# A change to a kernel

A Trainium2 kernel in raw Bass. Each change is traced through the code before it is run; then its result is given, and at the end why.

## The inputs

The reference program's inputs, by name, type and shape:

~~~text
x: float32 [32, 56, 56, 256]
L0_conv_dw_kernel: float32 [3, 3, 1, 256]
L0_conv_dw_bias: float32 [256]
L0_conv_pw_kernel: float32 [1, 1, 256, 256]
L0_conv_pw_bias: float32 [256]
L0_conv_gamma: float32 [256]
L0_conv_beta: float32 [256]
L0_conv_moving_mean: float32 [256]
L0_conv_moving_var: float32 [256]
L1_conv_w1: float32 [512, 512]
L1_conv_b1: float32 [512]
L1_conv_w2: float32 [512]
L1_conv_b2: float32 []
L1_conv_w_y: float32 [256]
~~~

## The kernel

This version passes the check below.

~~~python
import numpy as np
from contextlib import ExitStack
import concourse.bass as bass
from concourse import mybir
B, H, W, C = 32, 56, 56, 256
HID = 512
P = 128
CK = C // P
EPS = 1e-3
NB = 16
HALVES = B // NB
WI = P // NB
T = W // WI
COLS = W * NB
PADX = 2
RROW = (W + 2 * PADX) * NB
DROW = (W + 2) * NB
NROW = (W + 1) * NB
ROWS = HALVES * H
PAIRS = ROWS // 2
HPAIRS = H // 2
R_SLOTS, D_SLOTS, X_SLOTS, U_SLOTS, N_SLOTS = 6, 6, 2, 3, 2
XO_SLOTS, EO_SLOTS = 4, 4
PART_TILES = (4, 3)
CONV_AT = 0
ROW_AT = 21
HID_LAG = 6
FIRST_TICK = -20
TILES1 = ROWS * T
LAST_TICK = TILES1 - 1 + ROW_AT + HID_LAG + 3
CONV_TAPS = [(0, 0), (0, 1), (0, 2), (1, 0), (1, 2), (2, 0), (2, 1), (2, 2)]
RINGS = H // 2
Q = P // B
GROUPS = RINGS // Q
LEVELS = 8 * RINGS
STAGE_LEVELS = LEVELS // GROUPS
TILES = 1 + sum(STAGE_LEVELS * (GROUPS - s) for s in range(GROUPS))
WRAP_LEVEL = 6
PAD = 7
WIN = 7
HIST = PAD + LEVELS + 1
OUT_OF_RANGE = B * H * W
PRE_SLOTS, XT_SLOTS, OUT_SLOTS, BANKS, AHEAD = 6, 8, 4, 6, 4
X_BEHIND = 4
V_ROWS = 4
def ring_point(r, i):
    if i < 0 or i >= max(1, 8 * r):
        return None
    if r == 0:
        return H // 2, W // 2
    e, k = divmod(i, 2 * r)
    y, x = ((-r, -r + k), (-r + k, r), (r, r - k), (r - k, -r))[e]
    y, x = y + H // 2, x + W // 2
    return (y, x) if 0 <= y < H and 0 <= x < W else None
def live(level):
    return GROUPS - level // STAGE_LEVELS
def ring_of(g, q):
    return RINGS - Q + 1 - Q * g + q
def tile_sequence():
    seq = [(0, GROUPS)]
    for level in range(LEVELS):
        seq += [(level, g) for g in range(live(level) - 1, -1, -1)]
    return seq
SEQ = tile_sequence()
TILE_AT = {at: c for c, at in enumerate(SEQ)}
def held(c):
    level, g = SEQ[c]
    qs = [q for q in range(Q) if ring_of(g, q) >= 0 and ring_point(ring_of(g, q), level) is not None]
    assert qs and qs == list(range(qs[0], qs[-1] + 1))
    return qs[0], qs[-1] + 1
def groups_of(part, level):
    n = live(level)
    return (n // 2, n) if part == 0 else (0, n // 2)
def part_of(level, g):
    return 0 if g >= live(level) // 2 else 1
def coef_layout():
    at_in, at_own, o_in, o_own = {}, {}, 0, 0
    for level in range(LEVELS - 1):
        for part in range(2):
            g0, g1 = groups_of(part, level + 1)
            if g1 > g0:
                at_in[part, level], at_own[part, level] = o_in, o_own
                o_in += (g1 - g0 + 1) * WIN
                o_own += g1 - g0
    return at_in, at_own, o_in, o_own
AT_IN, AT_OWN, N_IN, N_OWN = coef_layout()
def wrap_of(level):
    r = (level + 2) // 8
    assert 8 * r == level + 2
    q = (r - 1) % Q
    g = (RINGS - Q + 1 + q - r) // Q
    assert ring_of(g, q) == r and g == live(level) - 1 and live(level + 1) == live(level)
    return g, q
def shape_tables():
    where = {ring_point(r, i): (r, i) for r in range(RINGS + 1) for i in range(max(1, 8 * r))
             if ring_point(r, i) is not None}
    assert len(where) == H * W
    img = np.arange(B)
    at_group = {ring_of(g, q): (g, q) for g in range(GROUPS + 1) for q in range(Q)}
    store_row = np.full((P, TILES), OUT_OF_RANGE, np.int32)
    for c, (level, g) in enumerate(SEQ):
        for q in range(*held(c)):
            y, x = ring_point(ring_of(g, q), level)
            store_row[B * q:B * (q + 1), c] = (img * H + y) * W + x
    wave_row = np.zeros((P, TILES1), np.int32)
    for h in range(HALVES):
        for y in range(H):
            for w in range(W):
                r, i = where[y, w]
                g, q = at_group[r]
                t, wl = divmod(w, WI)
                b16 = np.arange(NB)
                wave_row[wl * NB + b16, (h * H + y) * T + t] = TILE_AT[i, g] * P + q * B + 2 * b16 + h
    assert len(np.unique(wave_row)) == wave_row.size
    coef_in = np.zeros((P, N_IN), np.float32)
    coef_own = np.zeros((P, N_OWN), np.float32)
    wrap = np.zeros((P, 2, LEVELS // 8), np.float32)
    for level in range(LEVELS - 1):
        t = level + 1
        for r in range(1, RINGS + 1):
            if ring_point(r, t) is None:
                continue
            g, q = at_group[r]
            part = part_of(t, g)
            g0 = groups_of(part, t)[0]
            y, x = ring_point(r, t)
            near = [where[p] for p in ((y - 1, x), (y + 1, x), (y, x - 1), (y, x + 1)) if p in where]
            for r2, i2 in [p for p in near if p < (r, t)]:
                g2, q2 = at_group[r2]
                rows = slice(B * q2, B * (q2 + 1))
                if t == 8 * r - 1 and i2 == 0:
                    assert level % 8 == WRAP_LEVEL and wrap_of(level) == (g, q)
                    wrap[rows, 0 if r2 == r else 1, level // 8] = 1.0 / len(near)
                    continue
                d = t - i2
                if r2 == r:
                    assert d == 1
                    coef_own[rows, AT_OWN[part, level] + g - g0] = 1.0 / len(near)
                else:
                    assert r2 == r - 1 and 1 <= d <= WIN and g2 - g == (q == 0)
                    coef_in[rows, AT_IN[part, level] + (g2 - g0) * WIN + WIN - d] = 1.0 / len(near)
    part_i = np.arange(P)
    sel = np.zeros((P, V_ROWS + 2), np.float32)
    for i in range(V_ROWS):
        sel[:, i] = ((part_i < 3 * B) & (part_i % B == i)) | (part_i == 3 * B) | (part_i == 3 * B + 1)
    sel[:, V_ROWS] = part_i == 3 * B
    sel[:, V_ROWS + 1] = part_i == 3 * B + 1
    shift = np.zeros((P, 2, P), np.float32)
    shift[part_i[:P - B], 0, part_i[:P - B] + B] = 1.0
    shift[part_i[P - B:], 1, part_i[P - B:] - (P - B)] = 1.0
    return store_row, wave_row, coef_in, coef_own, wrap, sel, shift
TABLES = ("store_row", "wave_row", "coef_in", "coef_own", "wrap", "sel", "shift")
def pair_ops(k):
    return CK * len([ky for ky, kx in CONV_TAPS if 0 <= k % HPAIRS + ky - 1 < HPAIRS])
CONV_BEFORE = [sum(pair_ops(m) for m in range(k)) for k in range(PAIRS + 1)]
def conv_done_for(k_last):
    return CONV_BEFORE[k_last + 1]
def top_taps_done(k):
    return CONV_BEFORE[k] + (3 * CK if k % HPAIRS else 0)
def relu_needed(k, ky):
    return 2 * CK * (k + ky)
def row_at_tick(tick):
    R, n = divmod(tick - ROW_AT, T)
    return (R, n) if 0 <= R < ROWS else (None, n)
def build(nc, x, dwk, dwb, pwk, pwb, gamma, beta, mmean, mvar, w1, b1, w2, b2, wy,
          store_row, wave_row, coef_in, coef_own, wrap, sel, shift, s_pre, s_x, out):
    f32, f32r = mybir.dt.float32, mybir.dt.float32r
    bf16, i32 = mybir.dt.bfloat16, mybir.dt.int32
    ALU = mybir.AluOpType
    ACT = mybir.ActivationFunctionType
    AX = mybir.AxisListType
    ctx = ExitStack()
    with ctx:
        def sb(name, shape, dt=f32):
            return ctx.enter_context(nc.sbuf_tensor(name, shape, dt))
        def sem(name):
            return ctx.enter_context(nc.semaphore(name))
        relu_rows = sb("relu_rows", [P, R_SLOTS, CK, RROW])
        dw_rows = sb("dw_rows", [P, D_SLOTS, CK, DROW])
        near = sb("near", [P, N_SLOTS, CK, NROW])
        u_hi = sb("u_hi", [P, U_SLOTS, 2 * CK, HID], f32r)
        u_lo = sb("u_lo", [P, U_SLOTS, 2 * CK, HID], f32r)
        x_tok = sb("x_tok", [P, X_SLOTS, T * C])
        w_hi = sb("w_hi", [P, 2 * CK, HID], f32r)
        w_lo = sb("w_lo", [P, 2 * CK, HID], f32r)
        pw = sb("pw", [P, CK, C])
        ident = sb("ident", [P, P])
        xo = sb("xo", [P, XO_SLOTS, C])
        eo = sb("eo", [P, EO_SLOTS, HID])
        wave_idx = sb("wave_idx", [P, TILES1], i32)
        taps = sb("taps", [P, CK, 9])
        dwb_c = sb("dwb_c", [P, CK])
        bias_rows = sb("bias_rows", [P, C], bf16)
        pick = sb("pick", [P, P], bf16)
        v_rows = sb("v_rows", [P, HID])
        sel_sb = sb("sel_sb", [P, V_ROWS + 2])
        b2_col = sb("b2_col", [P, 1])
        psum = ctx.enter_context(nc.psum_tensor("psum", [P, 8, 512], f32))
        x_ps = psum[:, 0:2 * CK, :].rearrange("p (c a) n -> p c (a n)", c=CK)
        class Region:
            def __init__(self, flat, size):
                self.flat, self.size, self.at = flat, size, 0
            def take(self, size):
                a = self.flat[:, self.at:self.at + size]
                self.at += size
                assert self.at <= self.size
                return a
        in_relu = Region(relu_rows[:, :, :, :].rearrange("p a b c -> p (a b c)"), R_SLOTS * CK * RROW)
        coef_in_sb = in_relu.take(N_IN)
        coef_own_sb = in_relu.take(N_OWN)
        wrap_sb = in_relu.take(2 * (LEVELS // 8)).rearrange("p (k n) -> p k n", k=2)
        in_near = Region(near[:, :, :, :].rearrange("p a b c -> p (a b c)"), N_SLOTS * CK * NROW)
        hist = in_near.take((GROUPS + 1) * HIST).rearrange("p (g n) -> p g n", g=GROUPS + 1)
        shift_sb = in_near.take(2 * P).rearrange("p (k n) -> p k n", k=2)
        win = [in_near.take((GROUPS + 1) * WIN).rearrange("p (g n) -> p g n", n=WIN) for _ in range(2)]
        own = [in_near.take(3 * B) for _ in range(2)]
        inner = [in_near.take(3 * B + 1) for _ in range(2)]
        in_dw = Region(dw_rows[:, :, :, :].rearrange("p a b c -> p (a b c)"), D_SLOTS * CK * DROW)
        pre_t = in_dw.take(PRE_SLOTS * HID).rearrange("p (k n) -> p k n", k=PRE_SLOTS)
        x_t = in_dw.take(XT_SLOTS * C).rearrange("p (k n) -> p k n", k=XT_SLOTS)
        o_t = in_dw.take(OUT_SLOTS * C).rearrange("p (k n) -> p k n", k=OUT_SLOTS)
        store_idx = in_dw.take(TILES).bitcast(i32)
        w2_row = in_dw.take(HID)
        wy_row = in_dw.take(C)
        in_uhi = Region(u_hi[:, :, :, :].rearrange("p a b c -> p (a b c)"), U_SLOTS * 2 * CK * HID)
        v_sel = in_uhi.take(V_ROWS * HID).rearrange("p (k n) -> p k n", k=V_ROWS)
        s_rows = in_uhi.take(2 * P).rearrange("p (k n) -> p k n", k=2)
        su = Region(relu_rows[:, :, :, :].rearrange("p a b c -> p (a b c)"), R_SLOTS * CK * RROW)
        gam, bet, mme, mva, pwb_r, inv, cst, t0, t1 = (su.take(C) for _ in range(9))
        w1a = su.take(CK * HID).rearrange("p (k n) -> p k n", k=CK)
        w1b = su.take(CK * HID).rearrange("p (k n) -> p k n", k=CK)
        pw_t = su.take(CK * C).rearrange("p (k n) -> p k n", k=CK)
        cst_b = su.take(CK * P).rearrange("p (k n) -> p k n", k=CK)
        wy_b = su.take(CK * P).rearrange("p (k n) -> p k n", k=CK)
        wy_s = su.take(C)
        b1_r = su.take(HID)
        brow, brow2 = su.take(C), su.take(C)
        be = su.take(HID)
        tmp_r = u_hi[:, 0, 0:2, :]
        x_in = [sem(f"x_in{i}") for i in range(X_SLOTS)]
        wts_in = sem("wts_in")
        setup_pe, setup_v, setup_a, setup_p = sem("setup_pe"), sem("setup_v"), sem("setup_a"), sem("setup_p")
        x_transposed = sem("x_transposed")
        row_ready = sem("row_ready")
        centre_ready = sem("centre_ready")
        conv_step = sem("conv_step")
        near_step = sem("near_step")
        hi_ready = sem("hi_ready")
        lo_ready = sem("lo_ready")
        xp_ready = sem("xp_ready")
        xp_copied = sem("xp_copied")
        hid_ready = sem("hid_ready")
        hid_copied = sem("hid_copied")
        x_stored = [sem(f"x_stored{i}") for i in range(XO_SLOTS)]
        e_stored = [sem(f"e_stored{i}") for i in range(EO_SLOTS)]
        tabs_in = sem("tabs_in")
        rows_in = sem("rows_in")
        cleared = sem("cleared")
        pre_clear = sem("pre_clear")
        v_ready = sem("v_ready")
        pre_in = [sem(f"pre_in{i}") for i in range(PRE_SLOTS)]
        xt_in = [sem(f"xt_in{i}") for i in range(XT_SLOTS)]
        passed = sem("passed")
        pre_ready = sem("pre_ready")
        th_ready = sem("th_ready")
        y_ready = sem("y_ready")
        win_ready = sem("win_ready")
        in_ready = sem("in_ready")
        own_ready = sem("own_ready")
        s_turned = sem("s_turned")
        hi_row = sem("hi_row")
        s_ready = sem("s_ready")
        out_ready = sem("out_ready")
        tile_out = [sem(f"tile_out{i}") for i in range(OUT_SLOTS)]
        x_v = x.rearrange("b h (w t) c -> h b w (t c)", t=T)
        out_rows = out.rearrange("b h w c -> (b h w) c")
        def pair_rows(ring, k, c, col):
            return ring[:, 2 * (k % 3):2 * (k % 3) + 2, c, col:col + COLS]
        def near_slot(h, y):
            return near[:, (h * (H + 1) + y + 1) % N_SLOTS, :, :]
        def near_sum(R):
            return near_slot(R // H, R % H - 1)[:, :, NB:NB + COLS]
        def part_cols(part):
            a = sum(PART_TILES[:part]) * P
            return a, PART_TILES[part] * P
        block = ctx.enter_context(nc.Block())
        @block.sync
        def _(sp):
            bc = lambda a, n: a.partition_broadcast(P)
            loads = [
                (gam, bc(gamma, C)), (bet, bc(beta, C)), (mme, bc(mmean, C)), (mva, bc(mvar, C)),
                (pwb_r, bc(pwb, C)), (wy_s, bc(wy, C)), (b1_r, bc(b1, HID)), (b2_col[:, :], bc(b2, 1)),
                (pw[:, :, :], pwk.rearrange("a b (k p) n -> p (a b k) n", p=P)),
                (w1a, w1[0:C, :].rearrange("(k p) n -> p k n", p=P)),
                (w1b, w1[C:2 * C, :].rearrange("(k p) n -> p k n", p=P)),
                (wave_idx[:, :], wave_row), (sel_sb[:, :], sel),
            ]
            for dst, src in loads:
                sp.dma_start(dst, src).then_inc(wts_in, 16)
            for k in range(CK):
                sp.dma_start(taps[:, k, :], dwk.rearrange("a b o (k p) -> k p (a b o)", p=P)[k],
                             allow_slow_non_contiguous=True).then_inc(wts_in, 16)
            sp.dma_start(dwb_c[:, :], dwb.rearrange("(k p) -> p k", p=P),
                         allow_slow_non_contiguous=True).then_inc(wts_in, 16)
            for R in range(ROWS):
                if R >= X_SLOTS:
                    sp.wait_ge(x_transposed, CK * (R - X_SLOTS + 1))
                sp.dma_start(x_tok[:, R % X_SLOTS, :],
                             x_v[R % H, R // H:B:HALVES, :, :]).then_inc(x_in[R % X_SLOTS], 16)
            sp.wait_ge(conv_step, CONV_BEFORE[PAIRS])
            sp.dma_start(coef_in_sb, coef_in).then_inc(tabs_in, 16)
            sp.dma_start(coef_own_sb, coef_own).then_inc(tabs_in, 16)
            sp.dma_start(wrap_sb, wrap).then_inc(tabs_in, 16)
            sp.wait_ge(lo_ready, 4 * ROWS)
            sp.dma_start(shift_sb, shift).then_inc(tabs_in, 16)
            sp.wait_ge(xp_ready, TILES1)
            sp.dma_start(store_idx, store_row).then_inc(rows_in, 16)
            sp.dma_start(w2_row, w2.partition_broadcast(P)).then_inc(rows_in, 16)
            sp.dma_start(wy_row, wy.partition_broadcast(P)).then_inc(rows_in, 16)
            for i in range(XO_SLOTS):
                sp.wait_ge(x_stored[i], 16 * (TILES1 // XO_SLOTS))
            for i in range(EO_SLOTS):
                sp.wait_ge(e_stored[i], 16 * (TILES1 // EO_SLOTS))
            sp.wait_ge(pre_clear, 1)
            for n in range(TILES + X_BEHIND):
                c = n
                if c < TILES:
                    q0, q1 = held(c)
                    if c >= PRE_SLOTS:
                        sp.wait_ge(passed, c - PRE_SLOTS + 1)
                    sp.dma_start(pre_t[B * q0:B * q1, c % PRE_SLOTS, :],
                                 s_pre[c * P + B * q0:c * P + B * q1, :]).then_inc(pre_in[c % PRE_SLOTS], 16)
                c = n - X_BEHIND
                if c >= 0:
                    q0, q1 = held(c)
                    if c >= XT_SLOTS:
                        sp.wait_ge(out_ready, c - XT_SLOTS + 1)
                    sp.dma_start(x_t[B * q0:B * q1, c % XT_SLOTS, :],
                                 s_x[c * P + B * q0:c * P + B * q1, :]).then_inc(xt_in[c % XT_SLOTS], 16)
        @block.gpsimd
        def _(pool):
            pool.memset(ident[:, :], 0.0).then_inc(setup_p, 1)
            pool.memset(pick[:, :], 0.0)
            pool.memset(bias_rows[:, :], 0.0)
            pool.memset(dw_rows[:, :, :, :], 0.0).then_inc(setup_p, 1)
            pool.wait_ge(setup_p, 2)
            pool.affine_select(out=ident[:, :], in_=ident[:, :], compare_op=ALU.not_equal, fill=1.0,
                               base=0, pattern=[[-1, P]], channel_multiplier=1).then_inc(setup_p, 1)
            pool.wait_ge(setup_v, SETUP_V)
            pool.memset(relu_rows[:, :, :, :], 0.0).then_inc(setup_p, 1)
            for tick in range(FIRST_TICK, LAST_TICK + 1):
                n = tick - ROW_AT - 2
                if 0 <= n < TILES1:
                    pool.wait_ge(xp_copied, n + 1)
                    pool.indirect_dma_start(s_x, bass.IndirectOffsetOnAxis(wave_idx[:, n:n + 1], 0),
                                            xo[:, n % XO_SLOTS, :], None, bounds_check=TILES * P - 1,
                                            oob_is_err=False).then_inc(x_stored[n % XO_SLOTS], 16)
                n = tick - ROW_AT - HID_LAG - 2
                if 0 <= n < TILES1:
                    pool.wait_ge(hid_copied, n + 1)
                    pool.indirect_dma_start(s_pre, bass.IndirectOffsetOnAxis(wave_idx[:, n:n + 1], 0),
                                            eo[:, n % EO_SLOTS, :], None, bounds_check=TILES * P - 1,
                                            oob_is_err=False).then_inc(e_stored[n % EO_SLOTS], 16)
            pool.wait_ge(lo_ready, 4 * ROWS)
            pool.memset(hist, 0.0)
            for part in range(2):
                pool.memset(own[part], 0.0)
                last = pool.memset(inner[part], 0.0)
            last.then_inc(cleared, 1)
            pool.wait_ge(rows_in, 48)
            for c in range(TILES):
                pool.wait_ge(out_ready, c + 1)
                pool.indirect_dma_start(out_rows, bass.IndirectOffsetOnAxis(store_idx[:, c:c + 1], 0),
                                        o_t[:, c % OUT_SLOTS, :], None, bounds_check=OUT_OF_RANGE - 1,
                                        oob_is_err=False).then_inc(tile_out[c % OUT_SLOTS], 16)
            for i in range(OUT_SLOTS):
                pool.wait_ge(tile_out[i], 16 * len(range(i, TILES, OUT_SLOTS)))
        @block.scalar
        def _(act):
            act.wait_ge(setup_v, 1)
            act.activation(t1, t0, ACT.Sqrt).then_inc(setup_a, 1)
            act.wait_ge(setup_p, 4)
            for tick in range(FIRST_TICK, LAST_TICK + 1):
                n = tick - ROW_AT - HID_LAG - 1
                if 0 <= n < TILES1:
                    act.wait_ge(hid_ready, n + 1)
                    if n >= EO_SLOTS:
                        act.wait_ge(e_stored[n % EO_SLOTS], 16 * (n // EO_SLOTS))
                    act.activation(eo[:, n % EO_SLOTS, :], psum[:, 4 + n % 2, :], ACT.Copy).then_inc(hid_copied, 1)
                n = tick - ROW_AT - 1
                if 0 <= n < TILES1:
                    act.wait_ge(xp_ready, n + 1)
                    if n >= XO_SLOTS:
                        act.wait_ge(x_stored[n % XO_SLOTS], 16 * (n // XO_SLOTS))
                    act.activation(xo[:, n % XO_SLOTS, :], psum[:, 6 + n % 2, 0:C], ACT.Copy).then_inc(xp_copied, 1)
                R, n = row_at_tick(tick)
                if R is not None and n in (0, 3, 4, 5):
                    part, second = divmod((0, None, None, 1, 2, 3)[n], 2)
                    a, size = part_cols(part)
                    slot = (2 * R + part) % U_SLOTS
                    if second:
                        act.wait_ge(near_step, NEAR_DONE[R])
                        src = near_sum(R)[:, :, a:a + size]
                    else:
                        act.wait_ge(conv_step, conv_done_for(R // 2))
                        src = dw_rows[:, R % D_SLOTS, :, NB + a:NB + a + size]
                        back = 2 * R + part - U_SLOTS
                        if back >= 0:
                            act.wait_ge(hid_ready, back // 2 * T + (T if back % 2 else PART_TILES[0]))
                            act.wait_ge(lo_ready, 2 * back + 2)
                    act.activation(u_hi[:, slot, CK * second:CK * second + CK, 0:size], src,
                                   ACT.Copy).then_inc(hi_ready, 1)
                k, n = divmod(tick + 6, 2 * T)
                if n in (0, 2) and 0 <= k < PAIRS:
                    c = n // 2
                    act.wait_ge(row_ready, 2 * CK * (k + 1))
                    if k >= 3 and c == 0:
                        act.wait_ge(xp_ready, 2 * T * (k - 2))
                        act.wait_ge(lo_ready, 4 * 2 * (k - 2))
                    act.activation(pair_rows(dw_rows, k, c, NB), pair_rows(relu_rows, k, c, PADX * NB),
                                   ACT.Identity, bias=dwb_c[:, c:c + 1],
                                   scale=taps[:, c, 4:5]).then_inc(centre_ready, 1)
                r, n = divmod(tick + 19, T)
                if n in (0, 3) and 0 <= r < ROWS:
                    c = n // 3
                    act.wait_ge(x_transposed, CK * r + c + 1)
                    if r >= R_SLOTS and r % 2 == 0 and c == 0:
                        act.wait_ge(conv_step, top_taps_done(r // 2 - 2))
                    act.activation(relu_rows[:, r % R_SLOTS, c, PADX * NB:PADX * NB + COLS].rearrange(
                                       "p (w t b) -> p t b w", t=T, b=NB),
                                   x_ps[:, c, 0:COLS].rearrange("p (t b w) -> p t b w", b=NB, w=WI),
                                   ACT.Relu).then_inc(row_ready, 1)
            act.wait_ge(hid_ready, TILES1)
            for i in range(V_ROWS):
                last = act.activation(v_sel[:, i, :], v_rows[:, :], ACT.Copy, scale=sel_sb[:, i:i + 1])
            last.then_inc(v_ready, 1)
            for c in range(TILES):
                act.wait_ge(pre_ready, c + 1)
                act.activation(psum[:, c % BANKS, :], psum[:, c % BANKS, :], ACT.Tanh).then_inc(th_ready, 1)
                for part, level in HIGH_ROWS_AT.get(c, ()):
                    n = S_COUNT[part, level]
                    act.wait_ge(s_turned, n)
                    act.activation(s_rows[0:96, part, :], psum[0:96, BANKS + part, 0:P], ACT.Copy).then_inc(hi_row, 1)
        @block.vector
        def _(dve):
            done = [0]
            def link(ins):
                done[0] += 1
                ins.then_inc(setup_v, 1)
                dve.wait_ge(setup_v, done[0])
            dve.wait_ge(wts_in, 16 * N_W)
            link(dve.tensor_scalar(t0, mva, EPS, None, ALU.add))
            dve.wait_ge(setup_a, 1)
            link(dve.reciprocal(inv, t1))
            link(dve.tensor_tensor(inv, inv, t0, ALU.mult))
            link(dve.tensor_tensor(t1, t1, inv, ALU.add))
            link(dve.tensor_scalar(t1, t1, 0.5, None, ALU.mult))
            link(dve.reciprocal(inv, t1))
            link(dve.tensor_tensor(inv, inv, gam, ALU.mult))
            for k in range(CK):
                link(dve.tensor_tensor(pw[:, k, :], pw[:, k, :], inv, ALU.mult))
            link(dve.tensor_tensor(cst, pwb_r, mme, ALU.subtract))
            link(dve.tensor_tensor(cst, cst, inv, ALU.mult))
            link(dve.tensor_tensor(cst, cst, bet, ALU.add))
            dve.wait_ge(setup_p, 3)
            for p in (0, 32, 64):
                link(dve.memset(pick[p:p + 1, :], 1.0))
            assert done[0] == SETUP_CST
            dve.wait_ge(setup_pe, 1)
            link(dve.tensor_copy(pw_t[:, 0, :], psum[:, 1, 0:C]))
            link(dve.tensor_copy(pw_t[:, 1, :], psum[:, 1, C:2 * C]))
            link(dve.tensor_copy(cst_b, psum[:, 2, 0:C].rearrange("p (k n) -> p k n", k=CK)))
            link(dve.tensor_copy(wy_b, psum[:, 2, C:2 * C].rearrange("p (k n) -> p k n", k=CK)))
            assert done[0] == SETUP_T
            dve.wait_ge(setup_pe, 2)
            for k in range(CK):
                link(dve.tensor_copy(w_hi[:, k, :], psum[:, 2 + k, :]))
                link(dve.tensor_tensor(w_lo[:, k, :], psum[:, 2 + k, :], w_hi[:, k, :].bitcast(f32), ALU.subtract))
            for k in range(CK):
                link(dve.tensor_scalar(be, psum[:, 4 + k, :], 0.25, None, ALU.mult))
                link(dve.tensor_copy(w_hi[:, CK + k, :], be))
                link(dve.tensor_tensor(w_lo[:, CK + k, :], be, w_hi[:, CK + k, :].bitcast(f32), ALU.subtract))
            dve.wait_ge(setup_pe, 3)
            link(dve.tensor_tensor(be, b1_r, psum[:, 7, :], ALU.add))
            link(dve.tensor_copy(tmp_r[:, 0, :], psum[:, 6, :]))
            link(dve.tensor_copy(tmp_r[:, 1, :], be))
            v_hi, b_hi = tmp_r[:, 0, :].bitcast(f32), tmp_r[:, 1, :].bitcast(f32)
            for p in (0, 64):
                link(dve.tensor_copy(v_rows[p:p + 32, :], v_hi[p:p + 32, :]))
            link(dve.tensor_tensor(v_rows[32:64, :], psum[32:64, 6, :], v_hi[32:64, :], ALU.subtract))
            link(dve.tensor_tensor(be, be, b_hi, ALU.subtract))
            link(dve.tensor_scalar(v_rows[96:128, :], b_hi[96:128, :], sel_sb[96:128, V_ROWS:V_ROWS + 1],
                                   None, ALU.mult))
            link(dve.scalar_tensor_tensor(out=v_rows[96:128, :], in0=be[96:128, :],
                                          scalar=sel_sb[96:128, V_ROWS + 1:V_ROWS + 2], in1=v_rows[96:128, :],
                                          op0=ALU.mult, op1=ALU.add))
            link(dve.tensor_copy(brow, cst))
            for i, p in enumerate((0, 32, 64)):
                link(dve.tensor_copy(bias_rows[p:p + 1, :], brow[p:p + 1, :]))
                if i < 2:
                    for p2 in (0, 32, 64)[i + 1:]:
                        link(dve.tensor_copy(bias_rows[p2:p2 + 1, :], brow[p2:p2 + 1, :]))
                        link(dve.tensor_tensor(brow2[p2:p2 + 1, :], brow[p2:p2 + 1, :],
                                               bias_rows[p2:p2 + 1, :], ALU.subtract))
                        link(dve.tensor_copy(brow[p2:p2 + 1, :], brow2[p2:p2 + 1, :]))
            assert done[0] == SETUP_V
            near_ops = 0
            for tick in range(FIRST_TICK, LAST_TICK + 1):
                k, n = divmod(tick - CONV_AT, 2 * T)
                if 0 <= k < PAIRS:
                    total = pair_ops(k)
                    used = [tap for tap in CONV_TAPS if 0 <= k % HPAIRS + tap[0] - 1 < HPAIRS]
                    for i in range(total * n // (2 * T), total * (n + 1) // (2 * T)):
                        (ky, kx), c = used[i // CK], i % CK
                        dst = pair_rows(dw_rows, k, c, NB)
                        if i < CK:
                            dve.wait_ge(centre_ready, CK * k + c + 1)
                        else:
                            dve.wait_ge(conv_step, CONV_BEFORE[k] + i - CK + 1)
                        if c == 0 and (i == 0 or used[i // CK - 1][0] != ky):
                            dve.wait_ge(row_ready, relu_needed(k, ky))
                        dve.scalar_tensor_tensor(out=dst, in0=pair_rows(relu_rows, k + ky - 1, c, 2 * kx * NB),
                                                 scalar=taps[:, c, 3 * ky + kx:3 * ky + kx + 1], in1=dst,
                                                 op0=ALU.mult, op1=ALU.add).then_inc(conv_step, 1)
                R, n = row_at_tick(tick)
                if R is None:
                    continue
                h, y = divmod(R, H)
                if n == 0 and y < H - 1:
                    if R:
                        dve.wait_ge(lo_ready, 4 * R)
                    dve.wait_ge(conv_step, conv_done_for((R + 1) // 2))
                    dve.tensor_tensor(near_slot(h, y), dw_rows[:, R % D_SLOTS, :, 0:NROW],
                                      dw_rows[:, (R + 1) % D_SLOTS, :, NB:NB + NROW], ALU.add).then_inc(near_step, 1)
                    near_ops += 1
                if n == 1:
                    dve.wait_ge(near_step, near_ops)
                    if y == 0:
                        a = dw_rows[:, R % D_SLOTS, :, 2 * NB:2 * NB + COLS]
                    else:
                        a = near_slot(h, y - 1)[:, :, NB:NB + COLS]
                    if y == H - 1:
                        b = dw_rows[:, R % D_SLOTS, :, 0:COLS]
                    else:
                        b = near_slot(h, y)[:, :, 0:COLS]
                    dve.tensor_tensor(near_sum(R), a, b, ALU.add).then_inc(near_step, 1)
                    near_ops += 1
                if n == 2:
                    dve.wait_ge(near_step, near_ops)
                    full = near_sum(R)
                    if y in (0, H - 1):
                        dve.tensor_scalar(full, full, 4.0 / 3.0, None, ALU.mult).then_inc(near_step, 1)
                        near_ops += 1
                        dve.wait_ge(near_step, near_ops)
                    ends = full.rearrange("p c (w b) -> p c w b", b=NB)[:, :, 0:W:W - 1, :]
                    dve.tensor_scalar(ends, ends, 1.5 if y in (0, H - 1) else 4.0 / 3.0, None,
                                      ALU.mult).then_inc(near_step, 1)
                    near_ops += 1
                    assert near_ops == NEAR_DONE[R]
                if n >= 3:
                    part, second = divmod(n - 3, 2)
                    a, size = part_cols(part)
                    slot = (2 * R + part) % U_SLOTS
                    if second:
                        src = near_sum(R)[:, :, a:a + size]
                    else:
                        src = dw_rows[:, R % D_SLOTS, :, NB + a:NB + a + size]
                    dve.wait_ge(hi_ready, 4 * R + n - 2)
                    at = CK * second
                    dve.tensor_tensor(u_lo[:, slot, at:at + CK, 0:size], src,
                                      u_hi[:, slot, at:at + CK, 0:size].bitcast(f32),
                                      ALU.subtract).then_inc(lo_ready, 1)
            dve.wait_ge(xp_ready, TILES1)
            for i in range(PRE_SLOTS):
                last = dve.memset(pre_t[:, i, :], 0.0)
            last.then_inc(pre_clear, 1)
            dve.wait_ge(hid_ready, TILES1)
            for part in range(2):
                dve.memset(s_rows[0:96, part, :].bitcast(f32), 0.0)
                last = dve.memset(s_rows[96:128, part, :].bitcast(f32), 1.0)
            last.then_inc(s_ready, 1)
            dve.wait_ge(tabs_in, 64)
            dve.wait_ge(rows_in, 48)
            dve.wait_ge(cleared, 1)
            def y_of(c):
                level, g = SEQ[c]
                return hist[:, g, PAD + level:PAD + level + 1]
            def dot(c):
                dve.wait_ge(th_ready, c + 1)
                bank = psum[:, c % BANKS, :]
                dve.tensor_tensor_reduce(out=bank, in0=bank, in1=w2_row, scale=1.0, scalar=b2_col[:, 0:1],
                                         op0=ALU.mult, op1=ALU.add, accum_out=y_of(c)).then_inc(y_ready, 1)
            def finish(c):
                dve.wait_ge(y_ready, c + 1)
                dve.wait_ge(xt_in[c % XT_SLOTS], 16 * (c // XT_SLOTS + 1))
                if c >= OUT_SLOTS:
                    dve.wait_ge(tile_out[c % OUT_SLOTS], 16 * (c // OUT_SLOTS))
                dve.scalar_tensor_tensor(out=o_t[:, c % OUT_SLOTS, :], in0=wy_row, scalar=y_of(c),
                                         in1=x_t[:, c % XT_SLOTS, :], op0=ALU.mult,
                                         op1=ALU.add).then_inc(out_ready, 1)
            own_ops, in_ops = 0, 0
            def blocks(ap, i, n):
                return ap[:, 0:3 * B].rearrange("p (k n) -> p k n", k=3)[:, :, i:i + n]
            def thrice(ap, n):
                return ap.rearrange("p (o n) -> p o n", o=1).broadcast_to([P, 3, n])
            def neighbours(part, level, c):
                nonlocal own_ops, in_ops
                g0, g1 = groups_of(part, level + 1)
                n = g1 - g0
                at_in, at_own = AT_IN[part, level], AT_OWN[part, level]
                dve.wait_ge(y_ready, c + 1)
                dve.tensor_tensor(win[part][:, 0:n + 1, :], hist[:, g0:g1 + 1, level + 1:level + 1 + WIN],
                                  coef_in_sb[:, at_in:at_in + (n + 1) * WIN].rearrange("p (g w) -> p g w", w=WIN),
                                  ALU.mult).then_inc(win_ready, 1)
                dve.tensor_tensor(blocks(own[part], 0, n),
                                  thrice(hist[:, g0:g1, PAD + level:PAD + level + 1].rearrange("p g o -> p (g o)"), n),
                                  thrice(coef_own_sb[:, at_own:at_own + n], n), ALU.mult).then_inc(own_ready, 1)
                own_ops += 1
                dve.wait_ge(win_ready, S_COUNT[part, level])
                dve.tensor_reduce(blocks(inner[part], 0, n + 1),
                                  win[part][:, 0:n + 1, :].rearrange("p (o g) w -> p o g w", o=1).broadcast_to(
                                      [P, 3, n + 1, WIN]), axis=AX.X, op=ALU.add).then_inc(in_ready, 1)
                in_ops += 1
                if level % 8 == WRAP_LEVEL:
                    g, q = wrap_of(level)
                    if part_of(level + 1, g) == part:
                        body = level // 8
                        dve.wait_ge(own_ready, own_ops)
                        dve.scalar_tensor_tensor(out=blocks(own[part], g - g0, 1),
                                                 in0=thrice(hist[:, g, PAD:PAD + 1], 1),
                                                 scalar=wrap_sb[:, 0, body:body + 1],
                                                 in1=blocks(own[part], g - g0, 1), op0=ALU.mult,
                                                 op1=ALU.add).then_inc(own_ready, 1)
                        own_ops += 1
                        s = g if q else g + 1
                        dve.wait_ge(in_ready, in_ops)
                        dve.scalar_tensor_tensor(out=blocks(inner[part], s - g0, 1),
                                                 in0=thrice(hist[:, s, PAD:PAD + 1], 1),
                                                 scalar=wrap_sb[:, 1, body:body + 1],
                                                 in1=blocks(inner[part], s - g0, 1), op0=ALU.mult,
                                                 op1=ALU.add).then_inc(in_ready, 1)
                        in_ops += 1
                assert (own_ops, in_ops) == SUMS_DONE[part, level]
            def sum_rows(part, level):
                turned = psum[:, BANKS + part, 0:P]
                n = S_COUNT[part, level]
                dve.wait_ge(hi_row, n)
                dve.tensor_tensor(s_rows[64:96, part, :], turned[64:96, :],
                                  s_rows[64:96, part, :].bitcast(f32), ALU.subtract).then_inc(s_ready, 1)
            for c in range(TILES):
                dot(c)
                if c:
                    finish(c - 1)
                for part, level in SUM_ROWS_AT.get(c, ()):
                    sum_rows(part, level)
                for part, level in NEIGHBOURS_AT.get(c, ()):
                    neighbours(part, level, c)
                for part, level in SUM_ROWS_NOW.get(c, ()):
                    sum_rows(part, level)
            finish(TILES - 1)
        @block.tensor
        def _(pe):
            pe.wait_ge(setup_v, SETUP_CST)
            for k in range(CK):
                for m in range(CK):
                    pe.transpose(psum[:, 1, C * m + P * k:C * m + P * (k + 1)], pw[:, k, P * m:P * (m + 1)], ident[:, :])
            for k in range(CK):
                pe.transpose(psum[:, 2, P * k:P * (k + 1)], cst[:, P * k:P * (k + 1)], ident[:, :])
                last = pe.transpose(psum[:, 2, C + P * k:C + P * (k + 1)], wy_s[:, P * k:P * (k + 1)], ident[:, :])
            last.then_inc(setup_pe, 1)
            pe.wait_ge(setup_v, SETUP_T)
            for bank, rhs in ((2, w1a), (4, w1b)):
                for k in range(CK):
                    for m in range(CK):
                        last = pe.matmul(psum[:, bank + k, :], pw_t[:, m, P * k:P * (k + 1)], rhs[:, m, :],
                                         start=m == 0, stop=m == CK - 1)
            last.then_inc(setup_pe, 1)
            for m in range(CK):
                pe.matmul(psum[:, 6, :], wy_b[:, m, :], w1b[:, m, :], start=m == 0, stop=m == CK - 1)
            for rhs in (w1a, w1b):
                for m in range(CK):
                    last = pe.matmul(psum[:, 7, :], cst_b[:, m, :], rhs[:, m, :], start=rhs is w1a and m == 0,
                                     stop=rhs is w1b and m == CK - 1)
            last.then_inc(setup_pe, 1)
            pe.wait_ge(setup_v, SETUP_V)
            for tick in range(FIRST_TICK, LAST_TICK + 1):
                r, n = divmod(tick + 20, T)
                if n in (0, 3) and 0 <= r < ROWS:
                    c = n // 3
                    if c == 0:
                        pe.wait_ge(x_in[r % X_SLOTS], 16 * (r // X_SLOTS + 1))
                    if r:
                        pe.wait_ge(row_ready, CK * (r - 1) + c + 1)
                    for t in range(T):
                        last = pe.transpose(x_ps[:, c, P * t:P * (t + 1)],
                                            x_tok[:, r % X_SLOTS, t * C + c * P:t * C + (c + 1) * P], ident[:, :])
                    last.then_inc(x_transposed, 1)
                n = tick - ROW_AT
                if 0 <= n < TILES1:
                    R, t = divmod(n, T)
                    pe.wait_ge(conv_step, conv_done_for(R // 2))
                    if n >= 2:
                        pe.wait_ge(xp_copied, n - 1)
                    bank = psum[:, 6 + n % 2, 0:C]
                    pe.matmul(bank, pick[:, :], bias_rows[:, :], start=True, stop=False)
                    for c in range(CK):
                        last = pe.matmul(bank, dw_rows[:, R % D_SLOTS, c, NB + P * t:NB + P * (t + 1)], pw[:, c, :],
                                         start=False, stop=c == CK - 1)
                    last.then_inc(xp_ready, 1)
                n = tick - ROW_AT - HID_LAG
                if 0 <= n < TILES1:
                    R, t = divmod(n, T)
                    part = 0 if t < PART_TILES[0] else 1
                    slot = (2 * R + part) % U_SLOTS
                    at = P * (t - PART_TILES[0] * part)
                    pe.wait_ge(lo_ready, 4 * R + 2 * part + 2)
                    if n >= 2:
                        pe.wait_ge(hid_copied, n - 1)
                    bank = psum[:, 4 + n % 2, :]
                    for k in range(2 * CK):
                        hi, lo = u_hi[:, slot, k, at:at + P], u_lo[:, slot, k, at:at + P]
                        pe.matmul(bank, hi, w_hi[:, k, :], start=k == 0, stop=False)
                        pe.matmul(bank, hi, w_lo[:, k, :], start=False, stop=False)
                        last = pe.matmul(bank, lo, w_hi[:, k, :], start=False, stop=k == 2 * CK - 1)
                    last.then_inc(hid_ready, 1)
            pe.wait_ge(hid_copied, TILES1)
            pe.wait_ge(xp_copied, TILES1)
            def hand_over(c):
                pe.wait_ge(pre_in[c % PRE_SLOTS], 16 * (c // PRE_SLOTS + 1))
                if c >= BANKS:
                    pe.wait_ge(y_ready, c - BANKS + 1)
                pe.matmul(psum[:, c % BANKS, :], ident[:, :], pre_t[:, c % PRE_SLOTS, :], start=True,
                          stop=False).then_inc(passed, 1)
            def add_sums(c):
                level, g = SEQ[c]
                part = part_of(level, g) if c else 0
                row = g - groups_of(part, level)[0] if c else 0
                if level and c:
                    pe.wait_ge(s_ready, 1 + S_COUNT[part, level - 1])
                pe.matmul(psum[:, c % BANKS, :], s_rows[:, part, :], v_sel[:, row, :], start=False,
                          stop=True).then_inc(pre_ready, 1)
            def turn(part, level):
                a, b = own[part], inner[part]
                t = psum[0:96, BANKS + part, 0:P]
                own_n, in_n = SUMS_DONE[part, level]
                pe.wait_ge(own_ready, own_n)
                pe.wait_ge(in_ready, in_n)
                pe.matmul(t, a, ident[:, :], start=True, stop=False)
                pe.matmul(t, b[:, 0:3 * B], shift_sb[:, 0, :], start=False, stop=False)
                pe.matmul(t, b[:, 1:3 * B + 1], shift_sb[:, 1, :], start=False, stop=True).then_inc(s_turned, 1)
            pe.wait_ge(s_ready, 1)
            pe.wait_ge(v_ready, 1)
            pe.wait_ge(tabs_in, 64)
            pe.wait_ge(cleared, 1)
            for c in range(AHEAD):
                hand_over(c)
            for c in range(TILES):
                if c + AHEAD < TILES:
                    hand_over(c + AHEAD)
                add_sums(c)
                for part, level in TURN_AT.get(c, ()):
                    turn(part, level)
def sums_order():
    neighbours, turns, high, rows_late, rows_now, count, done = {}, {}, {}, {}, {}, {}, {}
    own_n = in_n = n = 0
    order = []
    for level in range(LEVELS - 1):
        for part in range(2):
            g0, g1 = groups_of(part, level + 1)
            if g1 == g0:
                continue
            last = TILE_AT[level, g0]
            use = TILE_AT[level + 1, g1 - 1]
            order.append((last, part, level, use))
    for last, part, level, use in sorted(order):
        n += 1
        count[part, level] = n
        own_n, in_n = own_n + 1, in_n + 1
        if level % 8 == WRAP_LEVEL and part_of(level + 1, wrap_of(level)[0]) == part:
            own_n, in_n = own_n + 1, in_n + 1
        done[part, level] = own_n, in_n
        neighbours.setdefault(last, []).append((part, level))
        turns.setdefault(min(last + 2, use - 1), []).append((part, level))
        late = min(last + 1, use - 1)
        high.setdefault(min(last + 2, use - 1), []).append((part, level))
        (rows_now if late == last else rows_late).setdefault(late, []).append((part, level))
    return neighbours, turns, high, rows_late, rows_now, count, done
NEIGHBOURS_AT, TURN_AT, HIGH_ROWS_AT, SUM_ROWS_AT, SUM_ROWS_NOW, S_COUNT, SUMS_DONE = sums_order()
NEAR_DONE = [sum(2 + (y < H - 1) + (y in (0, H - 1)) for y in (r % H for r in range(R + 1))) for R in range(ROWS)]
N_W = 16
SETUP_CST = 1 + 6 + CK + 3 + 3
SETUP_T = SETUP_CST + 4
SETUP_V = SETUP_T + 2 * CK + 3 * CK + 3 + 2 + 1 + 1 + 2 + 1 + (1 + 6) + (1 + 3) + 1
_INPUTS = ["x", "L0_conv_dw_kernel", "L0_conv_dw_bias", "L0_conv_pw_kernel", "L0_conv_pw_bias",
           "L0_conv_gamma", "L0_conv_beta", "L0_conv_moving_mean", "L0_conv_moving_var",
           "L1_conv_w1", "L1_conv_b1", "L1_conv_w2", "L1_conv_b2", "L1_conv_w_y"]
def kernel(**inputs):
    import concourse.bacc as bacc
    from concourse.bass_utils import run_bass_kernel_spmd
    nc = bacc.Bacc("TRN2", target_bir_lowering=False, num_devices=1)
    arrays, aps = {}, []
    named = [(n, np.ascontiguousarray(inputs[n])) for n in _INPUTS]
    named = [(n, a.reshape(1) if a.ndim == 0 else a) for n, a in named]
    named += list(zip(TABLES, shape_tables()))
    for n, a in named:
        arrays[n] = a
        aps.append(nc.dram_tensor(n, a.shape, mybir.dt.from_np(a.dtype), kind="ExternalInput").ap())
    s_pre = nc.dram_tensor("s_pre", (TILES * P, HID), mybir.dt.float32, kind="Internal").ap()
    s_x = nc.dram_tensor("s_x", (TILES * P, C), mybir.dt.float32, kind="Internal").ap()
    out = nc.dram_tensor("out", (B, H, W, C), mybir.dt.float32, kind="ExternalOutput").ap()
    build(nc, *aps, s_pre, s_x, out)
    r = run_bass_kernel_spmd(nc, [arrays], core_ids=[0])
    return r.results[0]["out"]
~~~

## The check

Each version is built for the chip and then run in the instruction-level simulator with its race detector on. The run must end, and the outputs must be finite and agree with the reference within bounds. A version can fail by a data race, a semaphore race, a deadlock, NaN or inf, wrong values, a read of memory that it has not written, or a refusal by the build. The simulator fills memory that was never written with NaN and refuses most reads of bytes that still belong to an earlier tile.

## Change 1, to the kernel above

~~~diff
--- before.py
+++ after.py
@@ -22,6 +22,7 @@
 R_SLOTS, D_SLOTS, X_SLOTS, U_SLOTS, N_SLOTS = 6, 6, 2, 3, 2
 XO_SLOTS, EO_SLOTS = 4, 4
 PART_TILES = (4, 3)
+XP_BANKS = 2
 CONV_AT = 0
 ROW_AT = 21
 HID_LAG = 6
@@ -190,8 +191,7 @@
         wave_idx = sb("wave_idx", [P, TILES1], i32)
         taps = sb("taps", [P, CK, 9])
         dwb_c = sb("dwb_c", [P, CK])
-        bias_rows = sb("bias_rows", [P, C], bf16)
-        pick = sb("pick", [P, P], bf16)
+        bias_all = sb("bias_all", [P, C])
         v_rows = sb("v_rows", [P, HID])
         sel_sb = sb("sel_sb", [P, V_ROWS + 2])
         b2_col = sb("b2_col", [P, 1])
@@ -234,7 +234,6 @@
         wy_b = su.take(CK * P).rearrange("p (k n) -> p k n", k=CK)
         wy_s = su.take(C)
         b1_r = su.take(HID)
-        brow, brow2 = su.take(C), su.take(C)
         be = su.take(HID)
         tmp_r = u_hi[:, 0, 0:2, :]
         x_in = [sem(f"x_in{i}") for i in range(X_SLOTS)]
@@ -247,6 +246,7 @@
         near_step = sem("near_step")
         hi_ready = sem("hi_ready")
         lo_ready = sem("lo_ready")
+        xp_filled = sem("xp_filled")
         xp_ready = sem("xp_ready")
         xp_copied = sem("xp_copied")
         hid_ready = sem("hid_ready")
@@ -280,6 +280,8 @@
             return near[:, (h * (H + 1) + y + 1) % N_SLOTS, :, :]
         def near_sum(R):
             return near_slot(R // H, R % H - 1)[:, :, NB:NB + COLS]
+        def xp_bank(n):
+            return psum[:, 6 + n % XP_BANKS, 0:C]
         def part_cols(part):
             a = sum(PART_TILES[:part]) * P
             return a, PART_TILES[part] * P
@@ -340,8 +342,6 @@
         @block.gpsimd
         def _(pool):
             pool.memset(ident[:, :], 0.0).then_inc(setup_p, 1)
-            pool.memset(pick[:, :], 0.0)
-            pool.memset(bias_rows[:, :], 0.0)
             pool.memset(dw_rows[:, :, :, :], 0.0).then_inc(setup_p, 1)
             pool.wait_ge(setup_p, 2)
             pool.affine_select(out=ident[:, :], in_=ident[:, :], compare_op=ALU.not_equal, fill=1.0,
@@ -380,6 +380,9 @@
             act.wait_ge(setup_v, 1)
             act.activation(t1, t0, ACT.Sqrt).then_inc(setup_a, 1)
             act.wait_ge(setup_p, 4)
+            act.wait_ge(setup_v, SETUP_V)
+            for n in range(XP_BANKS):
+                act.activation(xp_bank(n), bias_all[:, :], ACT.Copy).then_inc(xp_filled, 1)
             for tick in range(FIRST_TICK, LAST_TICK + 1):
                 n = tick - ROW_AT - HID_LAG - 1
                 if 0 <= n < TILES1:
@@ -392,7 +395,7 @@
                     act.wait_ge(xp_ready, n + 1)
                     if n >= XO_SLOTS:
                         act.wait_ge(x_stored[n % XO_SLOTS], 16 * (n // XO_SLOTS))
-                    act.activation(xo[:, n % XO_SLOTS, :], psum[:, 6 + n % 2, 0:C], ACT.Copy).then_inc(xp_copied, 1)
+                    act.activation(xo[:, n % XO_SLOTS, :], xp_bank(n), ACT.Copy).then_inc(xp_copied, 1)
                 R, n = row_at_tick(tick)
                 if R is not None and n in (0, 3, 4, 5):
                     part, second = divmod((0, None, None, 1, 2, 3)[n], 2)
@@ -430,6 +433,10 @@
                                        "p (w t b) -> p t b w", t=T, b=NB),
                                    x_ps[:, c, 0:COLS].rearrange("p (t b w) -> p t b w", b=NB, w=WI),
                                    ACT.Relu).then_inc(row_ready, 1)
+                n = tick - ROW_AT - 1
+                if 0 <= n < TILES1 - XP_BANKS:
+                    act.wait_ge(xp_copied, n + 1)
+                    act.activation(xp_bank(n), bias_all[:, :], ACT.Copy).then_inc(xp_filled, 1)
             act.wait_ge(hid_ready, TILES1)
             for i in range(V_ROWS):
                 last = act.activation(v_sel[:, i, :], v_rows[:, :], ACT.Copy, scale=sel_sb[:, i:i + 1])
@@ -462,9 +469,7 @@
             link(dve.tensor_tensor(cst, pwb_r, mme, ALU.subtract))
             link(dve.tensor_tensor(cst, cst, inv, ALU.mult))
             link(dve.tensor_tensor(cst, cst, bet, ALU.add))
-            dve.wait_ge(setup_p, 3)
-            for p in (0, 32, 64):
-                link(dve.memset(pick[p:p + 1, :], 1.0))
+            link(dve.tensor_copy(bias_all[:, :], cst))
             assert done[0] == SETUP_CST
             dve.wait_ge(setup_pe, 1)
             link(dve.tensor_copy(pw_t[:, 0, :], psum[:, 1, 0:C]))
@@ -494,15 +499,6 @@
             link(dve.scalar_tensor_tensor(out=v_rows[96:128, :], in0=be[96:128, :],
                                           scalar=sel_sb[96:128, V_ROWS + 1:V_ROWS + 2], in1=v_rows[96:128, :],
                                           op0=ALU.mult, op1=ALU.add))
-            link(dve.tensor_copy(brow, cst))
-            for i, p in enumerate((0, 32, 64)):
-                link(dve.tensor_copy(bias_rows[p:p + 1, :], brow[p:p + 1, :]))
-                if i < 2:
-                    for p2 in (0, 32, 64)[i + 1:]:
-                        link(dve.tensor_copy(bias_rows[p2:p2 + 1, :], brow[p2:p2 + 1, :]))
-                        link(dve.tensor_tensor(brow2[p2:p2 + 1, :], brow[p2:p2 + 1, :],
-                                               bias_rows[p2:p2 + 1, :], ALU.subtract))
-                        link(dve.tensor_copy(brow[p2:p2 + 1, :], brow2[p2:p2 + 1, :]))
             assert done[0] == SETUP_V
             near_ops = 0
             for tick in range(FIRST_TICK, LAST_TICK + 1):
@@ -660,6 +656,7 @@
             finish(TILES - 1)
         @block.tensor
         def _(pe):
+            pe.wait_ge(setup_p, 3)
             pe.wait_ge(setup_v, SETUP_CST)
             for k in range(CK):
                 for m in range(CK):
@@ -699,13 +696,11 @@
                 if 0 <= n < TILES1:
                     R, t = divmod(n, T)
                     pe.wait_ge(conv_step, conv_done_for(R // 2))
-                    if n >= 2:
-                        pe.wait_ge(xp_copied, n - 1)
-                    bank = psum[:, 6 + n % 2, 0:C]
-                    pe.matmul(bank, pick[:, :], bias_rows[:, :], start=True, stop=False)
+                    pe.wait_ge(xp_filled, n + 1)
+                    bank = xp_bank(n)
                     for c in range(CK):
                         last = pe.matmul(bank, dw_rows[:, R % D_SLOTS, c, NB + P * t:NB + P * (t + 1)], pw[:, c, :],
-                                         start=False, stop=c == CK - 1)
+                                         start=False, stop=c == CK - 1, skip_group_check=True)
                     last.then_inc(xp_ready, 1)
                 n = tick - ROW_AT - HID_LAG
                 if 0 <= n < TILES1:
@@ -788,9 +783,9 @@
 NEIGHBOURS_AT, TURN_AT, HIGH_ROWS_AT, SUM_ROWS_AT, SUM_ROWS_NOW, S_COUNT, SUMS_DONE = sums_order()
 NEAR_DONE = [sum(2 + (y < H - 1) + (y in (0, H - 1)) for y in (r % H for r in range(R + 1))) for R in range(ROWS)]
 N_W = 16
-SETUP_CST = 1 + 6 + CK + 3 + 3
+SETUP_CST = 1 + 6 + CK + 3 + 1
 SETUP_T = SETUP_CST + 4
-SETUP_V = SETUP_T + 2 * CK + 3 * CK + 3 + 2 + 1 + 1 + 2 + 1 + (1 + 6) + (1 + 3) + 1
+SETUP_V = SETUP_T + 2 * CK + 3 * CK + 3 + 2 + 1 + 1 + 2
 _INPUTS = ["x", "L0_conv_dw_kernel", "L0_conv_dw_bias", "L0_conv_pw_kernel", "L0_conv_pw_bias",
            "L0_conv_gamma", "L0_conv_beta", "L0_conv_moving_mean", "L0_conv_moving_var",
            "L1_conv_w1", "L1_conv_b1", "L1_conv_w2", "L1_conv_b2", "L1_conv_w_y"]
~~~

### Trace

1. The hunks in order.
- `XP_BANKS = 2` is new.
- `bias_rows` and `pick` (bf16) go. `bias_all` [128, 256] fp32 comes, a tensor of its own.
- `brow` and `brow2` leave region `su`, so `be` moves 512 elements down.
- Semaphore `xp_filled` is new.
- `xp_bank(n)` is `psum[:, 6 + n % 2, 0:C]`.
- Pool loses the memsets of `pick` and `bias_rows`.
- ACT waits for `setup_v >= SETUP_V` and copies `bias_all` into banks 6 and 7.
- The ACT copy to `xo` is renamed and has the same address.
- ACT refills `xp_bank(n)` at the end of a tick, for n < 782.
- DVE loses `wait_ge(setup_p, 3)` and three memsets, and gains a copy of `cst` into `bias_all`.
- DVE loses the split of the bias into bf16 rows.
- PE gains `wait_ge(setup_p, 3)`.
- PE waits on `xp_filled` in place of `xp_copied`. The `start=True` matmul goes, and both remaining matmuls have `start=False, skip_group_check=True`.
- `SETUP_CST` and `SETUP_V` are recounted.

2. Counts. The links before the first assert are: add 1; reciprocal, mult, add, scalar, reciprocal, mult 6; `pw` 2; `cst` 3; copy 1. That is 13 = 1+6+2+3+1. `SETUP_T` = 17. After it: 4, then 6, then 3 (`be` and two `tmp_r` copies), 2 copies, 1 subtract, 1 subtract, 2. The sum is 19, and the constant gives 4+6+3+2+1+1+2 = 19, so `SETUP_V` = 36. All three asserts hold. The removed pool memsets carried no increment, so `setup_p` still runs 1, 2, 3, 4.

3. The removed `dve.wait_ge(setup_p, 3)`. It ordered `ident` before the PE transposes by way of `setup_v`. Is `ident` now read early? `pe.wait_ge(setup_p, 3)` closes it: 3 is the increment of `affine_select`, issued behind `pool.wait_ge(setup_p, 2)`. Increment 4 needs `SETUP_V`, which needs PE, so 3 has one source. The memset of `dw_rows` still reaches DVE through ACT: `act.wait_ge(setup_p, 4)`, then `centre_ready`.

4. Operands and space. `bias_all` is 1024 bytes per partition, against 512 + 256 removed, a growth of 256 bytes. The total in bytes per partition: `relu_rows` 6·2·960·4 = 46080; `dw_rows` 6·2·928·4 = 44544; `near` 2·2·912·4 = 14592; `u_hi` and `u_lo` 24576 each; `x_tok` 14336; `w_hi` and `w_lo` 8192 each; `pw` 2048; `ident` 512; `xo` 4096; `eo` 8192; `wave_idx` 3136; `taps` 72; `dwb_c` 8; `bias_all` 1024; `v_rows` 2048; `sel_sb` 24; `b2_col` 4. The sum is 206252, against about 208 KiB = 212992 usable, so it fits. The new ACT instruction reads SBUF fp32 and writes PSUM fp32, a 4-byte dtype, which ScalarE may write. `cst` is filled on all 128 partitions from broadcast loads, and `bias_all` is written by link 13, before the ACT wait for 36. `bias_all` lies outside `relu_rows`, so the later pool memset does not touch it.

5. First fills against set-up. PE writes banks 6 and 7 in set-up, and DVE reads them: `psum[:, 7, :]` into `be`, `psum[:, 6, :]` into `tmp_r`, `psum[32:64, 6, :]` into `v_rows`. Could the ACT fill overwrite them early? All three are linked instructions below count 36, behind `dve.wait_ge(setup_pe, 3)`, and `act.wait_ge(setup_v, SETUP_V)` precedes the fills. They bring `xp_filled` to 1 (bank 6) and 2 (bank 7).

6. The ring by hand. `TILES1` = 112·7 = 784.
- n = 0: PE at tick 21 waits `xp_filled >= 1` and writes bank 6. ACT at tick 22 waits `xp_ready >= 1`, copies out, and `xp_copied` = 1. At the end of that tick it waits `xp_copied >= 1` and refills bank 6, `xp_filled` = 3.
- n = 2: PE waits for 3, the refill made after copy 0. It writes bank 6.
- n = 400: PE waits for 401, the refill after copy 398, bank 6.
- n = 783: PE waits for 784, the refill after copy 781, bank 7. Refills run n = 0..781, so the total is 2 + 782 = 784.
The removed wait `xp_copied >= n - 1` is implied, because the refill itself waits for that copy. Only ACT increments `xp_filled`. No access to a bank is left unordered.

7. Is there a cycle? The refill sits in ACT tick n+22 and serves PE at tick n+23. Earlier waits of ACT in that tick ask for `x_transposed`: for row r ACT is at tick 7r−19, and PE transposes at 7r−20, one tick before. `hid_ready >= n+1` and `xp_ready >= n+1` also come from the PE tick before. The waits `xp_ready >= 14(k−2)` at tick 14k−6 need tile 14k−29, issued at PE tick 14k−8. Every PE instruction needed lies ahead of the new PE wait, so nothing blocks.

8. Do the matmuls add onto the seed? No matmul in the loop has `start=True` on banks 6 and 7 any more. The Trainium skill, PSUM — Partial Sum Buffer, states that ScalarE writes neither set nor clear the written-bits, that a matmul without the first flag adds where the bit is set and overwrites where it is clear, and that only a seed of zero is safe in both cases. The seed here is not zero, so the bit state decides.
- Bank 6: `pe.matmul(psum[:, 6, :], wy_b[:, m, :], w1b[:, m, :], start=m == 0, ...)` clears the bank at m = 0 and writes all 128 partitions × 512 columns, which sets every bit.
- Bank 7: `pe.matmul(psum[:, 7, :], cst_b..., start=rhs is w1a and m == 0, ...)` does the same.
The same page states that the last flag has no effect on the bits, which stay set until a later first-flag matmul covers that bank. So columns 0..255 are set at n = 0 and n = 1.

9. Does anything clear them during the loop? The transposes write `x_ps`, which is `psum[:, 0:4, :]`. The hidden matmuls with `start=k == 0` write banks 4 and 5. A zero region is the one bank that holds the output, so banks 6 and 7 keep their bits. Each tile therefore yields `cst` + dw·pw over c = 0, 1. The old path summed three bf16 pieces of `cst` through `pick`; the fp32 seed is at least as exact.

10. The second phase. `turn` writes `psum[0:96, BANKS + part, 0:P]`, banks 6 and 7, with `start=True`. The last refill is ordered before PE tile 783 by `xp_filled >= 784`, and the last reads by `pe.wait_ge(xp_copied, TILES1)`. No refill follows, since n < 782. The group check on matmuls without a start is addressed by `skip_group_check=True`; its definition is not among the printed lines.

11. Weighing. Counts agree, the ring is ordered on first, middle and last trips, and no wait closes a cycle. The riskiest new access is the `start=False` matmul onto the ACT seed at n = 0 and n = 1. It is closed by the full-bank set-up matmuls into `psum[:, 6, :]` and `psum[:, 7, :]`, with `pe.wait_ge(xp_filled, n + 1)` for the order. Had the bits been clear, the bias would be lost and values would be wrong; the traced lines leave them set. The forecast is that this version passes.

Verdict before the run: it passes the check (chance of passing: 85 in 100).

### Result

The version passed the check. It also gave the right result on a Trainium2 chip.

## Why change 1 passed

A near version failed with a data race:

~~~text
PsumBankConflict: PSUM bank conflict (core 0): Activation READ(psum) and the earlier PE WRITE(psum) both use PSUM bank 6, partitions 0-31, and nothing orders them: the earlier instruction is PE instruction #119 and engine Activation is only synchronized with PE instructions through #108.
Prior Instruction I-37045 :  PE Matmult out=[dt.float32@psum_set+3328:[[4096, 128], [1, 256]]] in=[dt.float32@pw_set+256:[[512, 128], [1, 256]], dt.float32@dw_rows_set+1200:[[11136, 128], [1, 128]]] start_tensor_calc=False stop_tensor_calc=True tile_size=(128, 128) tile_position=(0, 0)  update:S[xp_ready]++1
[cut]
~~~

From that version to this one:

~~~diff
--- before.py
+++ after.py
@@ -23,5 +23,5 @@
 XO_SLOTS, EO_SLOTS = 4, 4
 PART_TILES = (4, 3)
-XP_BANKS = 4
+XP_BANKS = 2
 CONV_AT = 0
 ROW_AT = 21
@@ -282,6 +282,5 @@
             return near_slot(R // H, R % H - 1)[:, :, NB:NB + COLS]
         def xp_bank(n):
-            at = C * (n // 2 % 2)
-            return psum[:, 6 + n % 2, at:at + C]
+            return psum[:, 6 + n % XP_BANKS, 0:C]
         def part_cols(part):
             a = sum(PART_TILES[:part]) * P
@@ -398,7 +397,4 @@
                         act.wait_ge(x_stored[n % XO_SLOTS], 16 * (n // XO_SLOTS))
                     act.activation(xo[:, n % XO_SLOTS, :], xp_bank(n), ACT.Copy).then_inc(xp_copied, 1)
-                    if 1 <= n <= TILES1 - XP_BANKS:
-                        act.wait_ge(xp_copied, n)
-                        act.activation(xp_bank(n - 1), bias_all[:, :], ACT.Copy).then_inc(xp_filled, 1)
                 R, n = row_at_tick(tick)
                 if R is not None and n in (0, 3, 4, 5):
@@ -438,4 +434,8 @@
                                    x_ps[:, c, 0:COLS].rearrange("p (t b w) -> p t b w", b=NB, w=WI),
                                    ACT.Relu).then_inc(row_ready, 1)
+                n = tick - ROW_AT - 1
+                if 0 <= n < TILES1 - XP_BANKS:
+                    act.wait_ge(xp_copied, n + 1)
+                    act.activation(xp_bank(n), bias_all[:, :], ACT.Copy).then_inc(xp_filled, 1)
             act.wait_ge(hid_ready, TILES1)
             for i in range(V_ROWS):
~~~

The weakest place is the reuse of banks 6 and 7. The deciding rule comes from the Trainium skill, PSUM — Partial Sum Buffer: two engines on one bank × quadrant collide even on disjoint columns, so the guard goes by bank.

Here `psum[:, 6 + n % XP_BANKS, 0:C]` holds one tile per bank. Only two fills come first, so `pe.wait_ge(xp_filled, n + 1)` for tile 2 needs count 3, the refill behind `act.wait_ge(xp_copied, n + 1)` for tile 0.

The near version put two tiles in each bank with `at = C * (n // 2 % 2)` and `XP_BANKS = 4`. Four first fills met count 3 before any copy. In the message, 3328 = 6·512 + 256 is the upper half of bank 6, and 1200 = 928 + 16 + 2·128 is c = 1, t = 2: I-37045 ends tile 2. PE has 22 + 84 = 106 instructions before tile 0, so #108 ends tile 0, and 7 + 2 + 2 more give #119. The reader is the copy of tile 0 into `xo`, guarded by `xp_ready >= 1` alone: every later ACT read of bank 6 waits for #119 or a later PE instruction. The near version on a chip: not run.

The seed is added because the set-up matmuls left the written-bits of both banks set; the chip result agrees.

The trace in hindsight. Step 6 decided it: tile 2 waits for count 3, the refill after copy 0, and 2 + 782 = 784 fills serve 784 tiles. Steps 8 and 9 closed the other risk, the written-bits under a non-zero seed. Step 11 ranked the seed as riskiest and never stated the bank rule that the near version broke. Step 7 left out the `hid_ready` wait before the `u_hi` copy; it also needs only earlier PE ticks. Step 10 rested on the unprinted definition of `skip_group_check`; the version built and ran to the end, which settles that doubt and shows that the tensors of step 4 fit.

To carry over. When the slots of a PSUM ring are changed or filled ahead, check that the wait before each matmul implies that every earlier read of that bank has finished, not only the read of the same columns. When matmuls without a start add onto an engine-written seed, find the matmul that last set or cleared the bits of that bank.
